# Group-normalised self-attention with a residual add over 32 images

A Trainium2 kernel in raw Bass, and a series of changes to it. Each change is traced through the code, then its result is given.

For each of 32 images the kernel group-normalises the input and projects it with the folded query-key and value-output weights. It then forms the 1024 by 1024 scores in two chunks of 512 queries, applies a softmax with the true row maximum, and accumulates the result onto a copy of `x` in `out`. Each operand of the projections, the scores and the attention product is split into a high and a low float32r part, and three of the four partial products are summed in PSUM. The tensor engine cycles through eight banks, `ps_s[0..3]` and `ps_o[0..3]`, which the scalar and vector engines drain, while the sync and gpsimd queues move data. Ordering between engines rests on explicit semaphore counts, and those of the per-image work grow with the image index. In the prologue the weights and biases lie in `s_buf[1]` and `bv_wide` lies in `o_buf[1]`, before the loop uses those buffers.

## The reference

~~~python
import numpy as np
import jax
import jax.numpy as jnp
def _softmax(x, axis=-1):
    return jax.nn.softmax(x, axis=axis)
def _gelu(x):
    return jax.nn.gelu(x, approximate=True)
def _silu(x):
    return jax.nn.silu(x)
def _sigmoid(x):
    return jax.nn.sigmoid(x)
def _layernorm(x, axis=-1, eps=1e-5):
    m = jnp.mean(x, axis=axis, keepdims=True)
    v = jnp.var(x, axis=axis, keepdims=True)
    return (x - m) / jnp.sqrt(v + eps)
def _scatter_add(tgt, idx, src, axis=0):
    return tgt.at[idx].add(src)
def _segment_sum(src, seg, n):
    return jax.ops.segment_sum(src, seg, n)
kernel_name = 'mk_conv_preact_d1_conv_nhwc256_868303'
def setup_inputs(seed: int = 0):
    np.random.seed(seed)
    _w = jnp.asarray
    def _rec_inputs():
        import jax
        import jax.numpy as jnp
        _gk = jax.random.key(seed)
        x = 7.22e-05 + 1 * jax.random.normal(jax.random.fold_in(_gk, 1), (32, 32, 32, 256), jnp.float32)
        return x
    x = _rec_inputs()
    def _L0_conv_setup():
        import jax, jax.numpy as jnp
        import numpy as np
        C = 256
        key = jax.random.key(seed)
        ks = jax.random.split(key, 9)
        B, H, W = (32, 32, 32)
        s = C ** (-0.5)
        inputs = jax.random.normal(ks[0], (B, H, W, C), jnp.float32)
        Wq = jax.random.normal(ks[1], (C, C), jnp.float32) * s
        Wk = jax.random.normal(ks[2], (C, C), jnp.float32) * s
        Wv = jax.random.normal(ks[3], (C, C), jnp.float32) * s
        Wo = jax.random.normal(ks[4], (C, C), jnp.float32) * s
        bq = jnp.zeros((C,), jnp.float32)
        bk = jnp.zeros((C,), jnp.float32)
        bv = jnp.zeros((C,), jnp.float32)
        bo = jnp.zeros((C,), jnp.float32)
        return {'inputs': inputs, 'Wq': Wq, 'bq': bq, 'Wk': Wk, 'bk': bk, 'Wv': Wv, 'bv': bv, 'Wo': Wo, 'bo': bo}
    _L0_conv_all = _L0_conv_setup()
    _L0_conv_in = {k: v for k, v in _L0_conv_all.items() if k in ('Wq', 'bq', 'Wk', 'bk', 'Wv', 'bv', 'Wo', 'bo', )}
    del _L0_conv_all
    return {
        "x": x,
        "L0_conv_Wq": _L0_conv_in["Wq"],
        "L0_conv_bq": _L0_conv_in["bq"],
        "L0_conv_Wk": _L0_conv_in["Wk"],
        "L0_conv_bk": _L0_conv_in["bk"],
        "L0_conv_Wv": _L0_conv_in["Wv"],
        "L0_conv_bv": _L0_conv_in["bv"],
        "L0_conv_Wo": _L0_conv_in["Wo"],
        "L0_conv_bo": _L0_conv_in["bo"],
    }
def reference(x, L0_conv_Wq, L0_conv_bq, L0_conv_Wk, L0_conv_bk, L0_conv_Wv, L0_conv_bv, L0_conv_Wo, L0_conv_bo):
    import jax
    import jax.numpy as jnp
    def _L0_conv_ref(inputs, Wq, bq, Wk, bk, Wv, bv, Wo, bo):
        import jax, jax.numpy as jnp
        import numpy as np
        C = 256
        B, H, W, c = inputs.shape
        scale = jnp.float32(c) ** (-0.5)
        x = inputs.reshape(B, H * W, c)
        q = x @ Wq + bq
        k = x @ Wk + bk
        v = x @ Wv + bv
        scores = jnp.einsum('bnc,bmc->bnm', q, k) * scale
        attn = jax.nn.softmax(scores, axis=-1)
        attended = jnp.einsum('bnm,bmc->bnc', attn, v)
        out = attended @ Wo + bo
        return out.reshape(B, H, W, c)
    def _gn(v, G=32, eps=1e-5):
        B_, H_, W_, C_ = v.shape
        g = v.reshape(B_, H_, W_, G, C_ // G)
        m = jnp.mean(g, axis=(1, 2, 4), keepdims=True)
        s = jnp.var(g, axis=(1, 2, 4), keepdims=True)
        return ((g - m) / jnp.sqrt(s + eps)).reshape(v.shape)
    def _ln_c(v, eps=1e-6):
        m = jnp.mean(v, axis=-1, keepdims=True)
        s = jnp.var(v, axis=-1, keepdims=True)
        return (v - m) / jnp.sqrt(s + eps)
    def _ln_t(v, eps=1e-5):
        m = jnp.mean(v, axis=-1, keepdims=True)
        s = jnp.var(v, axis=-1, keepdims=True)
        return (v - m) / jnp.sqrt(s + eps)
    def _to_tokens(v):
        B_, H_, W_, C_ = v.shape
        return v.reshape(B_, H_ * W_, C_)
    def _from_tokens(t, like):
        return t.reshape(like.shape)
    x = x + _L0_conv_ref(_gn(x), L0_conv_Wq, L0_conv_bq, L0_conv_Wk, L0_conv_bk, L0_conv_Wv, L0_conv_bv, L0_conv_Wo, L0_conv_bo)
    return x
_drawn_inputs = setup_inputs
def setup_inputs(seed=0):
    import zlib
    import numpy as np
    out = dict(_drawn_inputs(seed))
    spreads = {'L0_conv_bq': (0.0, 0.8),
     'L0_conv_bk': (0.0, 0.8),
     'L0_conv_bv': (0.0, 0.1),
     'L0_conv_bo': (0.0, 0.1)}
    factors = {}
    for name, (base, spread) in spreads.items():
        noise = np.random.default_rng([zlib.crc32(name.encode()), seed]).standard_normal(out[name].shape)
        drawn = base * np.exp(spread * noise) if base else spread * noise
        out[name] = jnp.asarray(drawn.astype(out[name].dtype))
    for name, factor in factors.items():
        out[name] = (out[name] * factor).astype(out[name].dtype)
    return out
~~~

## The kernel

This version passes the check below.

~~~python
from contextlib import ExitStack
import concourse.bass as bass
from concourse import mybir
F32 = mybir.dt.float32
F32R = mybir.dt.float32r
ALU = mybir.AluOpType
ACT = mybir.ActivationFunctionType
AX_X = mybir.AxisListType.X
P = 128
GROUPS = 32
EPS = 1e-5
def attention_kernel(nc, x, x_turned, wq, bq, wk, bk, wv, bv, wo, bo, out):
    B, H, W, C = x.shape
    N = H * W
    T = N // P
    K = C // P
    CH = 2
    Q = N // CH
    TQ = Q // P
    GC = C // GROUPS
    PIECE = 2
    NP = T // PIECE
    SQ = 32
    NQ = P // SQ
    NG = SQ // GC
    QB = Q // SQ
    SB = 4
    VC = C + 2
    SCALE = float(C) ** -0.5
    x_v = x.rearrange("b h w c -> b (h w) c").rearrange("b (p t) c -> b p t c", t=T)
    out_v = out.rearrange("b h w c -> b (h w) c").rearrange("b (p t) c -> b p t c", t=T)
    with ExitStack() as ctx:
        def sb(name, shape, dt=F32):
            return ctx.enter_context(nc.sbuf_tensor(name, shape, dt))
        def sem(name):
            return ctx.enter_context(nc.semaphore(name))
        def banks(name, n):
            return [ctx.enter_context(nc.psum_tensor(f"{name}{i}", [P, 512], F32)) for i in range(n)]
        ps_s = banks("ps_s", SB)
        ps_o = banks("ps_o", TQ)
        ps_g = [ps_o[0], ps_o[1], ps_s[2], ps_s[3]]
        ps_turn = [ps_o[0], ps_o[1], ps_s[2]]
        ps_a, ps_vo, ps_gb, ps_ob, ps_idle = ps_s[0], ps_s[1], ps_s[3], ps_o[3], ps_o[2]
        ident = sb("ident", [P, P])
        ones = sb("ones", [P, P])
        minus_half = sb("minus_half", [P, NG])
        a_hi = sb("a_hi", [P, K, C], F32R)
        a_lo = sb("a_lo", [P, K, C], F32R)
        vo_hi = sb("vo_hi", [P, K, C], F32R)
        vo_lo = sb("vo_lo", [P, K, C], F32R)
        g_bias = sb("g_bias", [P, K])
        out_bias = sb("out_bias", [P, C])
        x_t = sb("x_t", [P, K, N])
        h_hi = sb("h_hi", [P, K, N], F32R)
        h_lo = sb("h_lo", [P, K, N], F32R)
        g_hi = sb("g_hi", [P, K, N], F32R)
        g_lo = sb("g_lo", [P, K, N], F32R)
        v_hi = sb("v_hi", [P, T, VC], F32R)
        v_lo = sb("v_lo", [P, T, C], F32R)
        bn_parts = sb("bn_parts", [P, K, 2, 6])
        chan = sb("chan", [P, 2, SQ])
        chan_turned = sb("chan_turned", [P, 2, SQ])
        mean_sum = sb("mean_sum", [P, NG])
        dev = sb("dev", [P, NG, GC])
        dev2 = sb("dev2", [P, NG, GC])
        spread = sb("spread", [P, NG, GC])
        var_sum = sb("var_sum", [P, NG])
        g_var = sb("g_var", [P, NG])
        group_stats = sb("group_stats", [P, 2, NG])
        norm = sb("norm", [P, 2, SQ])
        s_buf = [sb(f"s_buf{c}", [P, T, Q]) for c in range(CH)]
        p_hi = [sb(f"p_hi{c}", [P, T, Q], F32R) for c in range(CH)]
        p_lo = [sb(f"p_lo{c}", [P, T, Q], F32R) for c in range(CH)]
        top2 = sb("top2", [P, 2, Q])
        top_turned = sb("top_turned", [P, Q])
        part_max = sb("part_max", [P, QB])
        parts = sb("parts", [SQ, NQ, QB])
        query_max = sb("query_max", [P, QB])
        row_max = sb("row_max", [P, Q])
        rden = sb("rden", [P, T])
        o_buf = [sb(f"o_buf{c}", [P, TQ, C]) for c in range(CH)]
        raw = s_buf[1][:, 0:4, :].rearrange("p w (k n) -> p w k n", k=K)
        turned = s_buf[1][:, 4:7, :].rearrange("p w (k n) -> p w k n", k=K)
        tail = s_buf[1][:, 7, :]
        bq_col, bv_col = tail[:, 0:K], tail[:, K:2 * K]
        bo_row = tail[0:1, 8:8 + C]
        bv_wide = o_buf[1][:, 0, 0:K * P].rearrange("p (k n) -> p k n", k=K)
        wqk_in = sem("wqk_in")
        bq_in = sem("bq_in")
        bias_in = sem("bias_in")
        wvo_in = sem("wvo_in")
        const_step = sem("const_step")
        w_turned_ps = sem("w_turned_ps")
        w_turned = sem("w_turned")
        bv_ready = sem("bv_ready")
        fold_ps = sem("fold_ps")
        fold_hi = sem("fold_hi")
        fold_done = sem("fold_done")
        x_copied = [sem(f"x_copied{c}") for c in range(CH)]
        xt_landed = [sem(f"xt_landed{k}") for k in range(K)]
        bn_done = sem("bn_done")
        chan_done = sem("chan_done")
        chan_turned_done = sem("chan_turned_done")
        mean_step = sem("mean_step")
        spread_step = sem("spread_step")
        var_done = sem("var_done")
        rstd_done = sem("rstd_done")
        norm_done = sem("norm_done")
        first_h = sem("first_h")
        first_h_hi = sem("first_h_hi")
        first_h_lo = sem("first_h_lo")
        h_done = sem("h_done")
        h_hi_done = sem("h_hi_done")
        h_lo_done = sem("h_lo_done")
        g_ps = sem("g_ps")
        g_hi_done = sem("g_hi_done")
        g_lo_done = sem("g_lo_done")
        v_ps = sem("v_ps")
        v_hi_done = sem("v_hi_done")
        v_lo_done = sem("v_lo_done")
        s_ps = sem("s_ps")
        s_out = sem("s_out")
        top_step = sem("top_step")
        top_turned_done = sem("top_turned_done")
        part_max_done = sem("part_max_done")
        parts_gathered = sem("parts_gathered")
        query_max_done = sem("query_max_done")
        row_max_done = sem("row_max_done")
        diff_done = sem("diff_done")
        p_hi_done = sem("p_hi_done")
        p_done = sem("p_done")
        p_lo_done = sem("p_lo_done")
        o_ps = sem("o_ps")
        rden_done = sem("rden_done")
        o_out = sem("o_out")
        stored = [sem(f"stored{c}") for c in range(CH)]
        block = ctx.enter_context(nc.Block())
        def after(eng, semaphore, value):
            if not isinstance(value, int) or value > 0:
                eng.wait_ge(semaphore, value)
        def nothing(*_):
            pass
        def images(eng, body):
            body(0, True, False)
            with eng.Fori(1, B - 1) as b:
                body(b, False, False)
            body(B - 1, False, True)
        @block.sync
        def _(sp):
            def load_turned(b):
                after(sp, h_lo_done, b * 2)
                for k in range(K):
                    sp.dma_start(x_t[:, k, :], x_turned[b, k * P:(k + 1) * P, :]).then_inc(xt_landed[k], 16)
            def residual(b, c):
                after(sp, x_copied[c], b * 16)
                sp.dma_start(out_v[b, :, c * TQ:(c + 1) * TQ, :],
                             x_v[b, :, c * TQ:(c + 1) * TQ, :]).then_inc(x_copied[c], 16)
            def load_weight(n, w, landed):
                sp.dma_start(raw[:, n, :, :], w.rearrange("(k p) n -> p k n", p=P)).then_inc(landed, 16)
            load_turned(0)
            load_weight(0, wq, wqk_in)
            load_weight(1, wk, wqk_in)
            load_weight(2, wv, wvo_in)
            load_weight(3, wo, wvo_in)
            with nc.allow_non_contiguous_dma(reason="two short vectors, once"):
                sp.dma_start(bq_col, bq.rearrange("(k p) -> p k", p=P)).then_inc(bq_in, 16)
                sp.dma_start(bv_col, bv.rearrange("(k p) -> p k", p=P)).then_inc(bias_in, 16)
            sp.dma_start(bo_row, bo.rearrange("(a n) -> a n", a=1)).then_inc(bias_in, 16)
            residual(0, 0)
            residual(0, 1)
            def body(b, first, last):
                if not last:
                    load_turned(b + 1)
                    residual(b + 1, 0)
                    residual(b + 1, 1)
            images(sp, body)
            after(sp, x_copied[0], 16 * B)
            after(sp, x_copied[1], 16 * B)
            after(sp, stored[0], 16 * B)
            after(sp, stored[1], 16 * B)
        @block.gpsimd
        def _(pool):
            pool.memset(ident[:], 0.0).then_inc(const_step, 1)
            pool.memset(chan[:], 0.0).then_inc(const_step, 1)
            pool.memset(ones[:], 1.0).then_inc(const_step, 1)
            pool.memset(minus_half[:], -0.5).then_inc(const_step, 1)
            pool.memset(v_hi[:, :, C:C + 1].bitcast(F32), 1.0).then_inc(const_step, 1)
            pool.memset(v_hi[:, :, C + 1:VC].bitcast(F32), 0.0).then_inc(const_step, 1)
            pool.wait_ge(const_step, 6)
            pool.affine_select(out=ident[:], in_=ident[:], compare_op=ALU.not_equal, fill=1.0, base=0,
                               pattern=[[-1, P]], channel_multiplier=1).then_inc(const_step, 1)
            def store(b, c):
                after(pool, x_copied[c], b * 16 + 16)
                after(pool, o_out, b * 8 + (4 * c + 4))
                pool.dma_start(out_v[b, :, c * TQ:(c + 1) * TQ, :], o_buf[c][:],
                               accum_op=ALU.add).then_inc(stored[c], 16)
            def inverse_std(b):
                pool.wait_ge(var_done, b + 1)
                pool.tensor_tensor(group_stats[:, 1, :], g_var[:], minus_half[:], ALU.pow).then_inc(rstd_done, 1)
            inverse_std(0)
            def body(b, first, last):
                if not first:
                    store(b - 1, 1)
                if not last:
                    inverse_std(b + 1)
                store(b, 0)
            images(pool, body)
            store(B - 1, 1)
        @block.scalar
        def _(act):
            def h_parts(b):
                act.wait_ge(s_ps, b * 16)
                for k in range(K):
                    act.wait_ge(h_done, b * 2 + (k + 1))
                    nc.scalar.activation(h_hi[:, k, :], x_t[:, k, :], ACT.Copy).then_inc(h_hi_done, 1)
            def first_h_part(k, c, ready, done):
                act.wait_ge(ready, k + 1)
                cols = slice(c * Q, (c + 1) * Q)
                nc.scalar.activation(h_hi[:, k, cols], x_t[:, k, cols], ACT.Copy).then_inc(done, 1)
            def g_part(b, i):
                act.wait_ge(g_ps, b * 4 + (i + 1))
                c, k = i // 2, i % 2
                nc.scalar.activation(g_hi[:, k, c * Q:(c + 1) * Q], ps_g[i][:], ACT.Identity,
                                     bias=g_bias[:, k:k + 1]).then_inc(g_hi_done, 1)
            def v_part(b, i):
                act.wait_ge(v_ps, b * 4 + (i + 1))
                nc.scalar.activation(v_hi[:, 2 * i:2 * i + 2, 0:C], ps_g[i][:].rearrange("p (t n) -> p t n", t=2),
                                     ACT.Copy).then_inc(v_hi_done, 1)
            def scores_out(b, c, m):
                after(act, p_lo_done, b * 8 + (4 * c + m // PIECE + 1 - 8))
                act.wait_ge(s_ps, b * 16 + (8 * c + m + 1))
                nc.scalar.activation(s_buf[c][:, m, :], ps_s[(8 * c + m) % SB][:], ACT.Copy).then_inc(s_out, 1)
            def exponentials_hi(b, c, i):
                rows = slice(i * PIECE, (i + 1) * PIECE)
                if i == 0:
                    after(act, o_ps, b * 8 + (4 * c + 4 - 8))
                act.wait_ge(diff_done, b * 8 + (4 * c + i + 1))
                nc.scalar.activation(p_hi[c][:, rows, :], s_buf[c][:, rows, :], ACT.Exp,
                                     scale=SCALE).then_inc(p_hi_done, 1)
            def exponentials(b, c, i):
                piece = s_buf[c][:, i * PIECE:(i + 1) * PIECE, :]
                nc.scalar.activation(piece, piece, ACT.Exp, scale=SCALE).then_inc(p_done, 1)
            def turned_out(n):
                act.wait_ge(w_turned_ps, n + 1)
                nc.scalar.activation(turned[:, n, :, :], ps_turn[n][:].rearrange("p (k n) -> p k n", k=K),
                                     ACT.Copy).then_inc(w_turned, 1)
            def fold_first(hi, ps, value):
                act.wait_ge(fold_ps, value)
                nc.scalar.activation(hi[:], ps[:].rearrange("p (k n) -> p k n", k=K), ACT.Copy).then_inc(fold_hi, 1)
            turned_out(0)
            turned_out(1)
            turned_out(2)
            first_h_part(0, 0, first_h, first_h_hi)
            first_h_part(1, 0, first_h, first_h_hi)
            fold_first(a_hi, ps_a, 1)
            first_h_part(0, 1, h_done, h_hi_done)
            first_h_part(1, 1, h_done, h_hi_done)
            fold_first(vo_hi, ps_vo, 3)
            act.wait_ge(fold_done, 2)
            for i in range(4):
                g_part(0, i)
            def softmax_beside(b, c, project):
                for i in range(NP - 1):
                    exponentials_hi(b, c, i)
                    if i == 1:
                        project(2)
                    exponentials(b, c, i)
                    if i == 0:
                        project(0)
                        project(1)
                    elif i == 1:
                        project(3)
            def last_exponentials(b, c):
                exponentials_hi(b, c, NP - 1)
                exponentials(b, c, NP - 1)
            def first_softmax():
                for i in range(4):
                    v_part(0, i)
                exponentials_hi(0, 0, 0)
                scores_out(0, 1, 0)
                exponentials(0, 0, 0)
                scores_out(0, 1, 1)
                exponentials_hi(0, 0, 1)
                scores_out(0, 1, 2)
                exponentials(0, 0, 1)
                scores_out(0, 1, 3)
                for i in (2, 3):
                    exponentials_hi(0, 0, i)
                    exponentials(0, 0, i)
                for m in range(4, T):
                    scores_out(0, 1, m)
            def body(b, first, last):
                scores_out(b, 0, 0)
                if not first:
                    last_exponentials(b - 1, 1)
                for m in range(1, T):
                    scores_out(b, 0, m)
                if first:
                    first_softmax()
                else:
                    softmax_beside(b, 0, lambda i: v_part(b, i))
                    scores_out(b, 1, 0)
                    last_exponentials(b, 0)
                    for m in range(1, T):
                        scores_out(b, 1, m)
                if not last:
                    h_parts(b + 1)
                softmax_beside(b, 1, nothing if last else (lambda i: g_part(b + 1, i)))
            images(act, body)
            last_exponentials(B - 1, 1)
        @block.vector
        def _(dve):
            def channel_stats(b):
                for i in range(4):
                    h, k = i // 2, i % 2
                    if h == 0:
                        dve.wait_ge(xt_landed[k], b * 16 + 16)
                    nc.vector.bn_stats(bn_parts[:, k, h, :], x_t[:, k, h * Q:(h + 1) * Q]).then_inc(bn_done, 1)
            def channel_sums(b):
                for k in range(K):
                    nc.vector.bn_aggr(chan[:, :, k], bn_parts[:, k, :, :]).then_inc(chan_done, 1)
            def by_group(buf):
                return buf[:].unsqueeze(2).broadcast_to([P, NG, GC])
            def group_means(b):
                dve.wait_ge(chan_done, b * 2 + 2)
                nc.vector.transpose(chan_turned[:].rearrange("p s c -> p (s c)"),
                                    chan[:].rearrange("p s c -> p (s c)")).then_inc(chan_turned_done, 1)
                dve.wait_ge(chan_turned_done, b + 1)
                nc.vector.tensor_reduce(mean_sum[:], chan_turned[:, 0, :].rearrange("p (g c) -> p g c", c=GC), AX_X,
                                        ALU.add).then_inc(mean_step, 1)
            def group_spread(b):
                dve.wait_ge(mean_step, b * 2 + 1)
                nc.vector.scalar_tensor_tensor(out=dev[:], in0=by_group(mean_sum), scalar=-1.0 / GC,
                                               in1=chan_turned[:, 0, :].rearrange("p (g c) -> p g c", c=GC),
                                               op0=ALU.mult, op1=ALU.add).then_inc(spread_step, 1)
                nc.vector.tensor_scalar(group_stats[:, 0, :], mean_sum[:], 1.0 / GC, None,
                                        ALU.mult).then_inc(mean_step, 1)
                dve.wait_ge(spread_step, b * 4 + 1)
                nc.vector.tensor_tensor(dev2[:], dev[:], dev[:], ALU.mult).then_inc(spread_step, 1)
                dve.wait_ge(spread_step, b * 4 + 2)
                nc.vector.tensor_tensor(spread[:], chan_turned[:, 1, :].rearrange("p (g c) -> p g c", c=GC), dev2[:],
                                        ALU.add).then_inc(spread_step, 1)
            def group_variance(b):
                dve.wait_ge(spread_step, b * 4 + 3)
                nc.vector.tensor_reduce(var_sum[:], spread[:], AX_X, ALU.add).then_inc(spread_step, 1)
                dve.wait_ge(spread_step, b * 4 + 4)
                nc.vector.tensor_scalar(g_var[:], var_sum[:], 1.0 / GC, EPS, ALU.mult, ALU.add).then_inc(var_done, 1)
            def turn_back(b):
                dve.wait_ge(mean_step, b * 2 + 2)
                dve.wait_ge(rstd_done, b + 1)
                nc.vector.transpose(norm[:].rearrange("p s (g c) -> p (s g) c", c=GC),
                                    group_stats[:].rearrange("p s g -> p (s g)").unsqueeze(2)
                                    .broadcast_to([P, 2 * NG, GC])).then_inc(norm_done, 1)
            def normalise(b):
                dve.wait_ge(norm_done, b + 1)
                for k in range(K):
                    nc.vector.tensor_scalar(x_t[:, k, :], x_t[:, k, :], norm[:, 0, k:k + 1], norm[:, 1, k:k + 1],
                                            ALU.subtract, ALU.mult).then_inc(h_done, 1)
            def first_normalise(k, c, done):
                cols = slice(c * Q, (c + 1) * Q)
                nc.vector.tensor_scalar(x_t[:, k, cols], x_t[:, k, cols], norm[:, 0, k:k + 1], norm[:, 1, k:k + 1],
                                        ALU.subtract, ALU.mult).then_inc(done, 1)
            def first_h_rest(k, c, ready, done):
                cols = slice(c * Q, (c + 1) * Q)
                dve.wait_ge(ready, k + 1)
                nc.vector.tensor_tensor(h_lo[:, k, cols], x_t[:, k, cols], h_hi[:, k, cols].bitcast(F32),
                                        ALU.subtract).then_inc(done, 1)
            def h_rest(b, k):
                dve.wait_ge(h_hi_done, b * 2 + (k + 1))
                nc.vector.tensor_tensor(h_lo[:, k, :], x_t[:, k, :], h_hi[:, k, :].bitcast(F32),
                                        ALU.subtract).then_inc(h_lo_done, 1)
            def g_rest(b, i):
                c, k = i // 2, i % 2
                cols = slice(c * Q, (c + 1) * Q)
                dve.wait_ge(g_hi_done, b * 4 + (i + 1))
                nc.vector.scalar_tensor_tensor(out=g_lo[:, k, cols], in0=ps_g[i][:], scalar=g_bias[:, k:k + 1],
                                               in1=g_hi[:, k, cols].bitcast(F32), op0=ALU.add,
                                               op1=ALU.subtract).then_inc(g_lo_done, 1)
            def v_rest(b, i):
                dve.wait_ge(v_hi_done, b * 4 + (i + 1))
                nc.vector.tensor_tensor(v_lo[:, 2 * i:2 * i + 2, :], ps_g[i][:].rearrange("p (t n) -> p t n", t=2),
                                        v_hi[:, 2 * i:2 * i + 2, 0:C].bitcast(F32), ALU.subtract).then_inc(v_lo_done, 1)
            def maxima(b, c, step):
                s, top = s_buf[c], top2[:, 0, :]
                left, right, to, tiles = ((s[:, 0:2, :], s[:, 2:4, :], top2[:], 4),
                                          (top2[:], s[:, 4:6, :], top2[:], 6),
                                          (top, top2[:, 1, :], top, 6),
                                          (top, s[:, 6, :], top, 7),
                                          (top, s[:, 7, :], top, 8))[step]
                if step:
                    dve.wait_ge(top_step, b * 10 + (5 * c + step))
                dve.wait_ge(s_out, b * 16 + (8 * c + tiles))
                nc.vector.tensor_tensor(to, left, right, ALU.max).then_inc(top_step, 1)
            def part_maxima(b, c):
                dve.wait_ge(top_step, b * 10 + (5 * c + 5))
                nc.vector.transpose(top_turned[:], top2[:, 0, :]).then_inc(top_turned_done, 1)
                dve.wait_ge(top_turned_done, b * 2 + (c + 1))
                nc.vector.tensor_reduce(part_max[:], top_turned[:].rearrange("p (i k) -> p i k", k=SQ), AX_X,
                                        ALU.max).then_inc(part_max_done, 1)
            def query_maxima(b, c):
                dve.wait_ge(part_max_done, b * 2 + (c + 1))
                for a in range(NQ):
                    nc.vector.tensor_copy(parts[:, a, :], part_max[a * SQ:(a + 1) * SQ, :]).then_inc(parts_gathered, 1)
                dve.wait_ge(parts_gathered, (b * 2 + (c + 1)) * NQ)
                for a in range(NQ):
                    nc.vector.tensor_reduce(query_max[a * SQ:(a + 1) * SQ, :], parts[:].rearrange("p a i -> p i a"),
                                            AX_X, ALU.max).then_inc(query_max_done, 1)
            def row_maxima(b, c):
                dve.wait_ge(query_max_done, (b * 2 + (c + 1)) * NQ)
                nc.vector.transpose(row_max[:].rearrange("p (i k) -> p i k", k=SQ),
                                    query_max[:].unsqueeze(2).broadcast_to([P, QB, SQ])).then_inc(row_max_done, 1)
            def difference(b, c, i):
                piece = s_buf[c][:, i * PIECE:(i + 1) * PIECE, :]
                if i == 0:
                    dve.wait_ge(row_max_done, b * 2 + (c + 1))
                nc.vector.tensor_tensor(piece, piece, row_max[:].unsqueeze(1).broadcast_to([P, PIECE, Q]),
                                        ALU.subtract).then_inc(diff_done, 1)
            def p_rest(b, c, i):
                rows = slice(i * PIECE, (i + 1) * PIECE)
                if i == 0:
                    after(dve, o_ps, b * 8 + (4 * c + 4 - 8))
                dve.wait_ge(p_done, b * 8 + (4 * c + i + 1))
                nc.vector.tensor_tensor(p_lo[c][:, rows, :], s_buf[c][:, rows, :], p_hi[c][:, rows, :].bitcast(F32),
                                        ALU.subtract).then_inc(p_lo_done, 1)
            def finish(b, c, j):
                t = c * TQ + j
                dve.wait_ge(o_ps, b * 8 + (4 * c + j + 1))
                nc.vector.reciprocal(rden[:, t:t + 1], ps_o[j][:, C:C + 1]).then_inc(rden_done, 1)
                if j == 0:
                    dve.wait_ge(fold_done, 4)
                    after(dve, stored[c], b * 16)
                dve.wait_ge(rden_done, b * 8 + (4 * c + j + 1))
                nc.vector.scalar_tensor_tensor(out=o_buf[c][:, j, :], in0=ps_o[j][:, 0:C], scalar=rden[:, t:t + 1],
                                               in1=out_bias[:], op0=ALU.mult, op1=ALU.add).then_inc(o_out, 1)
            def fold_rest(n, hi, lo, ps):
                dve.wait_ge(fold_hi, n + 1)
                nc.vector.tensor_tensor(lo[:], ps[:].rearrange("p (k n) -> p k n", k=K),
                                        hi[:].bitcast(F32), ALU.subtract).then_inc(fold_done, 1)
            channel_stats(0)
            dve.wait_ge(const_step, 7)
            dve.wait_ge(bn_done, 4)
            channel_sums(0)
            group_means(0)
            group_spread(0)
            group_variance(0)
            turn_back(0)
            dve.wait_ge(norm_done, 1)
            first_normalise(0, 0, first_h)
            first_normalise(1, 0, first_h)
            first_normalise(0, 1, h_done)
            first_normalise(1, 1, h_done)
            first_h_rest(0, 0, first_h_hi, first_h_lo)
            first_h_rest(1, 0, first_h_hi, first_h_lo)
            fold_rest(0, a_hi, a_lo, ps_a)
            dve.wait_ge(bias_in, 16 * 2)
            for j in range(K):
                nc.vector.tensor_scalar(bv_wide[:, j, :], ones[:], bv_col[:, j:j + 1], None, ALU.mult).then_inc(bv_ready, 1)
            first_h_rest(0, 1, h_hi_done, h_lo_done)
            first_h_rest(1, 1, h_hi_done, h_lo_done)
            dve.wait_ge(fold_ps, 2)
            nc.vector.tensor_copy(g_bias[:], ps_gb[:, 0:K]).then_inc(fold_done, 1)
            fold_rest(1, vo_hi, vo_lo, ps_vo)
            dve.wait_ge(fold_ps, 4)
            nc.vector.tensor_copy(out_bias[:], ps_ob[:, 0:C]).then_inc(fold_done, 1)
            for i in range(4):
                g_rest(0, i)
            def second_stats():
                channel_stats(1)
                dve.wait_ge(bn_done, 8)
                channel_sums(1)
                group_means(1)
                group_spread(1)
                maxima(0, 0, 0)
                group_variance(1)
                maxima(0, 0, 1)
                turn_back(1)
                maxima(0, 0, 2)
                normalise(1)
                maxima(0, 0, 3)
                maxima(0, 0, 4)
            def first_softmax():
                part_maxima(0, 0)
                query_maxima(0, 0)
                row_maxima(0, 0)
                difference(0, 0, 0)
                for i in range(4):
                    v_rest(0, i)
                difference(0, 0, 1)
                p_rest(0, 0, 0)
                difference(0, 0, 2)
                p_rest(0, 0, 1)
                difference(0, 0, 3)
                p_rest(0, 0, 2)
                p_rest(0, 0, 3)
            def softmax_beside(b, c, finish_tile, h_next, project, next_stats, next_sums):
                part_maxima(b, c)
                finish_tile(0)
                query_maxima(b, c)
                finish_tile(1)
                row_maxima(b, c)
                h_next(0)
                h_next(1)
                difference(b, c, 0)
                difference(b, c, 1)
                finish_tile(2)
                difference(b, c, 2)
                next_stats()
                project(0)
                next_sums()
                finish_tile(3)
                project(1)
                p_rest(b, c, 0)
                project(2)
                difference(b, c, 3)
                project(3)
                p_rest(b, c, 1)
                p_rest(b, c, 2)
                p_rest(b, c, 3)
            def body(b, first, last):
                def next_stats():
                    channel_stats(b + 1)
                    dve.wait_ge(bn_done, b * 4 + 8)
                if first:
                    second_stats()
                    first_softmax()
                else:
                    for step in range(5):
                        maxima(b, 0, step)
                if last:
                    softmax_beside(b, 0, lambda j: finish(b - 1, 1, j), nothing, lambda i: v_rest(b, i),
                                   nothing, nothing)
                elif not first:
                    softmax_beside(b, 0, lambda j: finish(b - 1, 1, j), nothing, lambda i: v_rest(b, i),
                                   next_stats, lambda: channel_sums(b + 1))
                if not first and not last:
                    group_means(b + 1)
                    group_spread(b + 1)
                maxima(b, 1, 0)
                if not first and not last:
                    group_variance(b + 1)
                maxima(b, 1, 1)
                if not first and not last:
                    turn_back(b + 1)
                maxima(b, 1, 2)
                if not first and not last:
                    normalise(b + 1)
                maxima(b, 1, 3)
                maxima(b, 1, 4)
                softmax_beside(b, 1, lambda j: finish(b, 0, j), nothing if last else (lambda k: h_rest(b + 1, k)),
                               nothing if last else (lambda i: g_rest(b + 1, i)), nothing, nothing)
            images(dve, body)
            for j in range(TQ):
                finish(B - 1, 1, j)
        @block.tensor
        def _(pe):
            def product(ps, pairs, sem_done, start=True, stop=True):
                for n, (stationary, moving) in enumerate(pairs):
                    last = nc.tensor.matmul(ps, stationary, moving, start=start and n == 0,
                                            stop=stop and n == len(pairs) - 1)
                if sem_done is not None:
                    last.then_inc(sem_done, 1)
            wq_t, wk_t, wv_t = (turned[:, n, :, :] for n in range(3))
            wo_sb = raw[:, 3, :, :]
            def turn_weight(n):
                for j in range(K):
                    for k in range(K):
                        last = nc.tensor.transpose(ps_turn[n][:, j * C + k * P:j * C + (k + 1) * P],
                                                   raw[:, n, k, j * P:(j + 1) * P], ident[:])
                last.then_inc(w_turned_ps, 1)
            def fold(ps, left_t, right):
                for k in range(K):
                    product(ps[:, k * C:(k + 1) * C],
                            [(left_t[:, j, k * P:(k + 1) * P], right[:, j, :]) for j in range(K)],
                            fold_ps if k == K - 1 else None)
            def project_g(b, first=False):
                if first:
                    pe.wait_ge(first_h_hi, 2)
                    pe.wait_ge(first_h_lo, 2)
                else:
                    pe.wait_ge(h_hi_done, b * 2 + 2)
                    pe.wait_ge(h_lo_done, b * 2 + 2)
                for i in range(4):
                    c, k = i // 2, i % 2
                    if first and i == 2:
                        pe.wait_ge(h_hi_done, 2)
                        pe.wait_ge(h_lo_done, 2)
                    if i < 2:
                        after(pe, o_out, b * 8 + (i + 1 - 8))
                    elif i == 2:
                        after(pe, s_out, b * 16)
                    rows, cols = slice(k * P, (k + 1) * P), slice(c * Q, (c + 1) * Q)
                    product(ps_g[i][:], [(a[:, kk, rows], h[:, kk, cols]) for kk in range(K)
                                             for a, h in ((a_hi, h_hi), (a_hi, h_lo), (a_lo, h_hi))], g_ps)
            def project_v(b):
                for i in range(4):
                    if i < 2:
                        after(pe, o_out, b * 8 + (i + 1 - 4))
                    elif i == 2:
                        pe.wait_ge(s_out, b * 16 + 8)
                    for tt in range(2):
                        cols = slice((2 * i + tt) * P, (2 * i + tt + 1) * P)
                        product(ps_g[i][:, tt * C:(tt + 1) * C],
                                [(h[:, kk, cols], w[:, kk, :]) for kk in range(K)
                                 for h, w in ((h_hi, vo_hi), (h_hi, vo_lo), (h_lo, vo_hi))],
                                v_ps if tt == 1 else None)
            def scores(b, c, m):
                if m == 0:
                    pe.wait_ge(g_lo_done, b * 4 + (2 * c + 2))
                if m in (2, 3):
                    pe.wait_ge(v_lo_done if c else g_lo_done, b * 4 + (m + 1))
                after(pe, s_out, b * 16 + (8 * c + m + 1 - SB))
                rows, cols = slice(m * P, (m + 1) * P), slice(c * Q, (c + 1) * Q)
                product(ps_s[(8 * c + m) % SB][:], [(h[:, kk, rows], g[:, kk, cols]) for kk in range(K)
                                                    for h, g in ((h_hi, g_hi), (h_hi, g_lo), (h_lo, g_hi))], s_ps)
            def attend(b, c, j):
                if j == 0:
                    pe.wait_ge(v_lo_done, b * 4 + 4)
                if j >= 2:
                    after(pe, o_out, b * 8 + (4 * c + j + 1 - 4))
                ps, cols = ps_o[j], slice(j * P, (j + 1) * P)
                for m in range(T):
                    if j == 0 and m % PIECE == 0:
                        pe.wait_ge(p_lo_done, b * 8 + (4 * c + m // PIECE + 1))
                    nc.tensor.matmul(ps[:, 0:VC], p_hi[c][:, m, cols], v_hi[:, m, :], start=m == 0, stop=False)
                    nc.tensor.matmul(ps[:, 0:C], p_hi[c][:, m, cols], v_lo[:, m, :], start=False, stop=False)
                    last = nc.tensor.matmul(ps[:, 0:VC], p_lo[c][:, m, cols], v_hi[:, m, :], start=False,
                                            stop=m == T - 1)
                last.then_inc(o_ps, 1)
            pe.wait_ge(const_step, 7)
            for _ in range(12):
                nc.tensor.matmul(ps_idle[:, 0:P], ident[:], ones[:], start=True, stop=True)
            pe.wait_ge(wqk_in, 16 * 2)
            turn_weight(0)
            turn_weight(1)
            pe.wait_ge(wvo_in, 16 * 2)
            turn_weight(2)
            pe.wait_ge(w_turned, 2)
            fold(ps_a, wq_t, wk_t)
            pe.wait_ge(bq_in, 16)
            for k in range(K):
                product(ps_gb[:, k:k + 1], [(wk_t[:, j, k * P:(k + 1) * P], bq_col[:, j:j + 1]) for j in range(K)],
                        fold_ps if k == K - 1 else None)
            pe.wait_ge(w_turned, 3)
            fold(ps_vo, wv_t, wo_sb)
            pe.wait_ge(bv_ready, K)
            product(ps_ob[:, 0:C], [(bv_wide[:, j, :], wo_sb[:, j, :]) for j in range(K)]
                    + [(ones[0:1, :], bo_row)], fold_ps)
            pe.wait_ge(fold_done, 2)
            project_g(0, True)
            pe.wait_ge(fold_done, 4)
            def body(b, first, last):
                for m in range(T):
                    scores(b, 0, m)
                if not first:
                    for j in range(TQ):
                        attend(b - 1, 1, j)
                project_v(b)
                for m in range(T):
                    scores(b, 1, m)
                for j in range(TQ):
                    attend(b, 0, j)
                if not last:
                    project_g(b + 1)
            images(pe, body)
            for j in range(TQ):
                attend(B - 1, 1, j)
_INS = ['x'] + [f'L0_conv_{n}' for n in ('Wq', 'bq', 'Wk', 'bk', 'Wv', 'bv', 'Wo', 'bo')]
_OUTS = [((32, 32, 32, 256), 'float32')]
def kernel(**inputs):
    import numpy as _np
    import concourse.bacc as _bacc
    from concourse import mybir as _mybir
    from concourse.bass_utils import run_bass_kernel_spmd as _run
    nc = _bacc.Bacc("TRN2", target_bir_lowering=False, num_devices=1)
    arrays, args = {}, []
    for name in _INS:
        a = _np.ascontiguousarray(inputs[name])
        arrays[f"in_{name}_dram"] = a
        args.append(nc.dram_tensor(f"in_{name}_dram", a.shape, _mybir.dt.from_np(a.dtype), kind="ExternalInput").ap())
    for i, (shape, dtype) in enumerate(_OUTS):
        dt = _mybir.dt.from_np(_np.dtype(dtype))
        args.append(nc.dram_tensor(f"out_{i}_dram", shape, dt, kind="ExternalOutput").ap())
    B, H, W, C = arrays["in_x_dram"].shape
    x_turned = arrays["in_x_dram"].reshape(B, P, H * W // P, C).transpose(0, 3, 2, 1).reshape(B, C, H * W)
    arrays["in_x_turned_dram"] = _np.ascontiguousarray(x_turned)
    turned = nc.dram_tensor("in_x_turned_dram", x_turned.shape, _mybir.dt.float32, kind="ExternalInput").ap()
    attention_kernel(nc, args[0], turned, *args[1:])
    r = _run(nc, [arrays], core_ids=[0])
    got = tuple(r.results[0][f"out_{i}_dram"] for i in range(len(_OUTS)))
    return got[0]
~~~

## The check

Each version is built for the chip and then run in the instruction-level simulator with its race detector on. The run must end, and the outputs must be finite and agree with the reference within bounds. A version can fail by a data race (a PSUM bank conflict among them), a semaphore race, a deadlock, NaN or inf, wrong values, a read of memory that it has not written, or a refusal by the build. The simulator fills memory that was never written with NaN and refuses most reads of bytes that still belong to an earlier tile.

## Change 1, to the kernel above

~~~diff
--- before.py
+++ after.py
@@ -40,7 +40,7 @@
         ps_o = banks("ps_o", TQ)
         ps_g = [ps_o[0], ps_o[1], ps_s[2], ps_s[3]]
         ps_turn = [ps_o[0], ps_o[1], ps_s[2]]
-        ps_a, ps_vo, ps_gb, ps_ob, ps_idle = ps_s[0], ps_s[1], ps_s[3], ps_o[3], ps_o[2]
+        ps_a, ps_vo, ps_gb, ps_ob = ps_s[0], ps_o[2], ps_s[3], ps_o[3]
         ident = sb("ident", [P, P])
         ones = sb("ones", [P, P])
         minus_half = sb("minus_half", [P, NG])
@@ -255,7 +255,6 @@
             fold_first(a_hi, ps_a, 1)
             first_h_part(0, 1, h_done, h_hi_done)
             first_h_part(1, 1, h_done, h_hi_done)
-            fold_first(vo_hi, ps_vo, 3)
             act.wait_ge(fold_done, 2)
             for i in range(4):
                 g_part(0, i)
@@ -274,6 +273,7 @@
                 exponentials_hi(b, c, NP - 1)
                 exponentials(b, c, NP - 1)
             def first_softmax():
+                fold_first(vo_hi, ps_vo, 3)
                 for i in range(4):
                     v_part(0, i)
                 exponentials_hi(0, 0, 0)
@@ -452,18 +452,15 @@
             first_h_rest(0, 0, first_h_hi, first_h_lo)
             first_h_rest(1, 0, first_h_hi, first_h_lo)
             fold_rest(0, a_hi, a_lo, ps_a)
-            dve.wait_ge(bias_in, 16 * 2)
-            for j in range(K):
-                nc.vector.tensor_scalar(bv_wide[:, j, :], ones[:], bv_col[:, j:j + 1], None, ALU.mult).then_inc(bv_ready, 1)
             first_h_rest(0, 1, h_hi_done, h_lo_done)
             first_h_rest(1, 1, h_hi_done, h_lo_done)
             dve.wait_ge(fold_ps, 2)
             nc.vector.tensor_copy(g_bias[:], ps_gb[:, 0:K]).then_inc(fold_done, 1)
-            fold_rest(1, vo_hi, vo_lo, ps_vo)
-            dve.wait_ge(fold_ps, 4)
-            nc.vector.tensor_copy(out_bias[:], ps_ob[:, 0:C]).then_inc(fold_done, 1)
             for i in range(4):
                 g_rest(0, i)
+            dve.wait_ge(bias_in, 16 * 2)
+            for j in range(K):
+                nc.vector.tensor_scalar(bv_wide[:, j, :], ones[:], bv_col[:, j:j + 1], None, ALU.mult).then_inc(bv_ready, 1)
             def second_stats():
                 channel_stats(1)
                 dve.wait_ge(bn_done, 8)
@@ -482,6 +479,9 @@
                 part_maxima(0, 0)
                 query_maxima(0, 0)
                 row_maxima(0, 0)
+                fold_rest(1, vo_hi, vo_lo, ps_vo)
+                dve.wait_ge(fold_ps, 4)
+                nc.vector.tensor_copy(out_bias[:], ps_ob[:, 0:C]).then_inc(fold_done, 1)
                 difference(0, 0, 0)
                 for i in range(4):
                     v_rest(0, i)
@@ -626,10 +626,8 @@
                     last = nc.tensor.matmul(ps[:, 0:VC], p_lo[c][:, m, cols], v_hi[:, m, :], start=False,
                                             stop=m == T - 1)
                 last.then_inc(o_ps, 1)
+            pe.wait_ge(wqk_in, 16 * 2)
             pe.wait_ge(const_step, 7)
-            for _ in range(12):
-                nc.tensor.matmul(ps_idle[:, 0:P], ident[:], ones[:], start=True, stop=True)
-            pe.wait_ge(wqk_in, 16 * 2)
             turn_weight(0)
             turn_weight(1)
             pe.wait_ge(wvo_in, 16 * 2)
@@ -641,22 +639,27 @@
                 product(ps_gb[:, k:k + 1], [(wk_t[:, j, k * P:(k + 1) * P], bq_col[:, j:j + 1]) for j in range(K)],
                         fold_ps if k == K - 1 else None)
             pe.wait_ge(w_turned, 3)
-            fold(ps_vo, wv_t, wo_sb)
-            pe.wait_ge(bv_ready, K)
-            product(ps_ob[:, 0:C], [(bv_wide[:, j, :], wo_sb[:, j, :]) for j in range(K)]
-                    + [(ones[0:1, :], bo_row)], fold_ps)
             pe.wait_ge(fold_done, 2)
             project_g(0, True)
-            pe.wait_ge(fold_done, 4)
+            def second_fold():
+                fold(ps_vo, wv_t, wo_sb)
+                pe.wait_ge(bv_ready, K)
+                product(ps_ob[:, 0:C], [(bv_wide[:, j, :], wo_sb[:, j, :]) for j in range(K)]
+                        + [(ones[0:1, :], bo_row)], fold_ps)
+                pe.wait_ge(fold_done, 3)
             def body(b, first, last):
                 for m in range(T):
                     scores(b, 0, m)
-                if not first:
+                if first:
+                    second_fold()
+                else:
                     for j in range(TQ):
                         attend(b - 1, 1, j)
                 project_v(b)
                 for m in range(T):
                     scores(b, 1, m)
+                if first:
+                    pe.wait_ge(fold_done, 4)
                 for j in range(TQ):
                     attend(b, 0, j)
                 if not last:
~~~

The change moves the value-output fold and the output bias from the prologue into the first image, puts `ps_vo` in `ps_o[2]`, and drops the twelve warm-up matmuls. Two things are to be checked: whether `second_fold` finishes reading `wv_t`, `wo_sb` and `bo_row` before `scores_out(0, 1, m)` overwrites `s_buf[1]`, and whether the waits on `fold_ps`, `fold_hi`, `bv_ready` and `fold_done` form no cycle.

`second_fold()` reads `wv_t` and `wo_sb` in `fold(ps_vo, wv_t, wo_sb)` and `bo_row` in the `ps_ob` product, ahead of `project_v(b)` and `scores(b, 1, m)` on the tensor queue. The first write into `s_buf[1]` after the prologue is `scores_out(0, 1, 0)`, which waits for `s_ps` at 9. `scores(b, 0, m)` gives 8, and the ninth comes from `scores(0, 1, 0)`. The Trainium skill, "TensorE: Matmul & The Clock Gate", states that matmuls complete in program order, so all three operands have been read at 9.

`fold_ps` reaches 3 and 4 from `w_turned` at 3 and `bv_ready` at 2. The vector engine builds `bv_wide` right after `g_rest`, before it waits for either count. `fold_first(vo_hi, ps_vo, 3)` raises `fold_hi` to 2, `fold_rest(1, vo_hi, vo_lo, ps_vo)` raises `fold_done` to 3, and the `out_bias` copy raises it to 4. The vector work ahead of these needs `s_out` at 8 and the statistics of image 1, neither of which needs `fold_done` at 3. The tensor engine waits for 3 before `project_v` and for 4 before `attend` rewrites `ps_o[2]` and `ps_o[3]`, so the chain runs one way.

Verdict: it passes the check.

Result: the version passed the check.

## Change 2, to the kernel above

~~~diff
--- before.py
+++ after.py
@@ -273,22 +273,6 @@
             def last_exponentials(b, c):
                 exponentials_hi(b, c, NP - 1)
                 exponentials(b, c, NP - 1)
-            def first_softmax():
-                for i in range(4):
-                    v_part(0, i)
-                exponentials_hi(0, 0, 0)
-                scores_out(0, 1, 0)
-                exponentials(0, 0, 0)
-                scores_out(0, 1, 1)
-                exponentials_hi(0, 0, 1)
-                scores_out(0, 1, 2)
-                exponentials(0, 0, 1)
-                scores_out(0, 1, 3)
-                for i in (2, 3):
-                    exponentials_hi(0, 0, i)
-                    exponentials(0, 0, i)
-                for m in range(4, T):
-                    scores_out(0, 1, m)
             def body(b, first, last):
                 scores_out(b, 0, 0)
                 if not first:
@@ -296,13 +280,13 @@
                 for m in range(1, T):
                     scores_out(b, 0, m)
                 if first:
-                    first_softmax()
-                else:
-                    softmax_beside(b, 0, lambda i: v_part(b, i))
-                    scores_out(b, 1, 0)
-                    last_exponentials(b, 0)
-                    for m in range(1, T):
-                        scores_out(b, 1, m)
+                    for i in range(4):
+                        v_part(b, i)
+                softmax_beside(b, 0, nothing if first else (lambda i: v_part(b, i)))
+                scores_out(b, 1, 0)
+                last_exponentials(b, 0)
+                for m in range(1, T):
+                    scores_out(b, 1, m)
                 if not last:
                     h_parts(b + 1)
                 softmax_beside(b, 1, nothing if last else (lambda i: g_part(b + 1, i)))
~~~

The change removes the scalar engine's `first_softmax`, so the first image runs its four `v_part` calls and then the `softmax_beside` order of the other images. Two things are to be checked: whether this order and the vector engine's unchanged `first_softmax` wait on each other without a cycle, and whether each `scores_out(0, 1, m)` still drains its `ps_s` bank before `scores` rewrites it.

After its four `v_part` calls the scalar queue runs `exponentials_hi` and `exponentials` for pieces 0, 1 and 2, then `scores_out(b, 1, 0)`, then piece 3. The vector queue runs `difference` 0, four `v_rest`, `difference` 1, `p_rest` 0, `difference` 2, `p_rest` 1, `difference` 3, `p_rest` 2 and 3. `v_rest(0, i)` needs `v_part(0, i)`, fed by `project_v(0)`, whose largest wait is `s_out` at 8, already reached. Piece `i` needs `diff_done` at `i + 1`; `difference` 2 stands behind `p_done` at 1 and `difference` 3 behind 2. Through the vector queue, piece 2 therefore depends on piece 0 and piece 3 on piece 1, both earlier on the scalar queue, and pieces 0 and 1 depend on no other piece. `scores_out(0, 1, 0)` needs `s_ps` at 9, from a product that needs `g_lo_done` at 4 and `s_out` at 5. No cycle closes.

`scores(0, 1, m)` waits for `s_out` at `m + 5`. For `m` of 0 to 3 that is 5 to 8, the drains of `scores(0, 0, 4)` to `scores(0, 0, 7)`; banks 2 and 3 also wait for `v_lo_done` at 3 and 4. For `m` of 4 to 7 it is 9 to 12, the drain of product `m - 4` from the same bank. Every bank is emptied before its rewrite.

Verdict: it passes the check.

Result: the version passed the check.

## Change 3, on top of change 2

~~~diff
--- before.py
+++ after.py
@@ -427,6 +427,9 @@
             group_means(0)
             group_spread(0)
             group_variance(0)
+            dve.wait_ge(bias_in, 16 * 2)
+            for j in range(K):
+                nc.vector.tensor_scalar(bv_wide[:, j, :], ones[:], bv_col[:, j:j + 1], None, ALU.mult).then_inc(bv_ready, 1)
             turn_back(0)
             dve.wait_ge(norm_done, 1)
             first_normalise(0, 0, first_h)
@@ -436,9 +439,6 @@
             first_h_rest(0, 0, first_h_hi, first_h_lo)
             first_h_rest(1, 0, first_h_hi, first_h_lo)
             fold_rest(0, a_hi, a_lo, ps_a)
-            dve.wait_ge(bias_in, 16 * 2)
-            for j in range(K):
-                nc.vector.tensor_scalar(bv_wide[:, j, :], ones[:], bv_col[:, j:j + 1], None, ALU.mult).then_inc(bv_ready, 1)
             first_h_rest(0, 1, h_hi_done, h_lo_done)
             first_h_rest(1, 1, h_hi_done, h_lo_done)
             dve.wait_ge(fold_ps, 2)
@@ -611,7 +611,7 @@
                                             stop=m == T - 1)
                 last.then_inc(o_ps, 1)
             pe.wait_ge(const_step, 7)
-            for _ in range(12):
+            for _ in range(22):
                 nc.tensor.matmul(ps_idle[:, 0:P], ident[:], ones[:], start=True, stop=True)
             pe.wait_ge(wqk_in, 16 * 2)
             turn_weight(0)
~~~

The change moves the wait on `bias_in` and the building of `bv_wide` ahead of `turn_back(0)`, and raises the warm-up matmuls from 12 to 22. Two things are to be checked: whether `bias_in` reaches `16 * 2` without anything the vector engine does later, and whether the extra writes to `ps_idle` touch no bank that holds a live result.

`bias_in` takes 16 from the `bv_col` load and 16 from the `bo_row` load. On the sync queue these follow `load_turned(0)` and the weight loads; `load_turned(0)` calls `after(sp, h_lo_done, b * 2)` with 0, which emits no wait. Both are issued with nothing from the vector engine, so 32 arrives while `turn_back(0)` is still to come. `ones` is whole by then, because `dve.wait_ge(const_step, 7)` stands before `channel_sums(0)` and 7 counts all six memsets and the `affine_select`. `bv_ready` still reaches 2 before the `ps_ob` product, as `pe.wait_ge(bv_ready, K)` requires.

`ps_idle` is `ps_o[2]`, and all 22 matmuls write its columns `0:P` at the head of the tensor queue. Up to the first `attend`, the rest of the prologue, `project_g`, `scores` and `project_v` write `ps_s[0..3]`, `ps_o[0]`, `ps_o[1]` and `ps_o[3]`. The next product in `ps_o[2]` is `attend(0, 0, 2)`, whose `start=m == 0` overwrites columns `0:VC`. `finish` reads columns 0 to 256 of it after `o_ps` reaches 3, so the bank holds no live result during the warm-up.

Verdict: it passes the check.

Result: the version passed the check.

## Change 4, on top of change 1

~~~diff
--- before.py
+++ after.py
@@ -87,7 +87,6 @@
         bv_wide = o_buf[1][:, 0, 0:K * P].rearrange("p (k n) -> p k n", k=K)
         wqk_in = sem("wqk_in")
         bq_in = sem("bq_in")
-        bias_in = sem("bias_in")
         wvo_in = sem("wvo_in")
         const_step = sem("const_step")
         w_turned_ps = sem("w_turned_ps")
@@ -164,8 +163,8 @@
             load_weight(3, wo, wvo_in)
             with nc.allow_non_contiguous_dma(reason="two short vectors, once"):
                 sp.dma_start(bq_col, bq.rearrange("(k p) -> p k", p=P)).then_inc(bq_in, 16)
-                sp.dma_start(bv_col, bv.rearrange("(k p) -> p k", p=P)).then_inc(bias_in, 16)
-            sp.dma_start(bo_row, bo.rearrange("(a n) -> a n", a=1)).then_inc(bias_in, 16)
+                sp.dma_start(bv_col, bv.rearrange("(k p) -> p k", p=P)).then_inc(wvo_in, 16)
+            sp.dma_start(bo_row, bo.rearrange("(a n) -> a n", a=1)).then_inc(wvo_in, 16)
             residual(0, 0)
             residual(0, 1)
             def body(b, first, last):
@@ -458,7 +457,7 @@
             nc.vector.tensor_copy(g_bias[:], ps_gb[:, 0:K]).then_inc(fold_done, 1)
             for i in range(4):
                 g_rest(0, i)
-            dve.wait_ge(bias_in, 16 * 2)
+            dve.wait_ge(wvo_in, 16 * 4)
             for j in range(K):
                 nc.vector.tensor_scalar(bv_wide[:, j, :], ones[:], bv_col[:, j:j + 1], None, ALU.mult).then_inc(bv_ready, 1)
             def second_stats():
~~~

The change removes `bias_in`, makes the `bv_col` and `bo_row` loads increment `wvo_in`, and has the vector engine wait for `16 * 4` before building `bv_wide`. Two things are to be checked: whether `bv_ready` orders the landing of `bo_row` before `second_fold` reads it, and whether `wvo_in` at `16 * 2` means `raw[:, 2]` and `raw[:, 3]` have landed when the tensor engine passes its wait.

`bo_row` is read by the `ps_ob` product in `second_fold`, behind `pe.wait_ge(bv_ready, K)`. `bv_ready` comes from the two `tensor_scalar` calls, which follow `dve.wait_ge(wvo_in, 16 * 4)`. Four loads of 16 make exactly 64, so that wait passes only with all four landed, and `bv_ready` at 2 carries this to the tensor engine. This place holds.

`pe.wait_ge(wvo_in, 16 * 2)` still stands before `turn_weight(2)`, but `wvo_in` now counts `wv`, `wo`, `bv_col` and `bo_row`. The sync queue issues all four without a wait between them, so all can be in flight together. The Trainium skill, "DMA: Bandwidth & Descriptors", states that each participating engine posts its own +1 and that an intermediate value does not tell which bytes have landed. Eleven engines that have finished `wv`, `wo` and `bv_col` give 33, while five engines still owe their share of `wv`. The wait passes, and `turn_weight(2)` reads `raw[:, 2]` with partitions missing. `fold(ps_vo, wv_t, wo_sb)` reads `raw[:, 3]` before the wait on `bv_ready`.

Verdict: it fails with a semaphore race.

Result: the version failed with a semaphore race.

~~~text
SemaphoreRace: PE (I-1248) waits for semaphore $102 wvo_in >= 32, which can be met by SP (I-56) (incremented it to 16), SP (I-57) (incremented it to 32) and also by SP (I-59) (incremented it to 48), SP (I-60) (incremented it to 64): on hardware the wait may pass after either.
~~~
